# A change to a kernel

A Trainium2 kernel in raw Bass. Each change is traced through the code before it is run; then its result is given, and at the end why.

## The inputs

From the reference program:

~~~python
kernel_name = 'mk_decoder_preln_d2_seqx_r8_e7a213'
~~~

The reference program's inputs, by name, type and shape:

~~~text
x: float32 [2, 512, 128]
ctx_1024: float32 [2, 77, 128]
mask_BxSxS2_bk1: bool [2, 512, 77]
mask_Bx1x1xS2_if1: int32 [2, 1, 1, 77]
L0_attn_W_in: float32 [384, 128]
L0_attn_W_out: float32 [128, 128]
L0_attn_W_g1: float32 [128, 128]
L0_attn_W_g2: float32 [128, 128]
L0_attn_ln_w: float32 [128]
L0_xattn_Wq: float32 [128, 128]
L0_xattn_bq: float32 [128]
L0_xattn_Wk: float32 [128, 128]
L0_xattn_bk: float32 [128]
L0_xattn_Wv: float32 [128, 128]
L0_xattn_bv: float32 [128]
L0_xattn_Wo: float32 [128, 128]
L0_xattn_bo: float32 [128]
L0_ffn_Wr: float32 [128, 8]
L0_ffn_br: float32 [8]
L0_ffn_W1: float32 [8, 128, 256]
L0_ffn_W3: float32 [8, 128, 256]
L0_ffn_W2: float32 [8, 256, 128]
L1_attn_Wq: float32 [128, 128]
L1_attn_bq: float32 [128]
L1_attn_Wk: float32 [128, 128]
L1_attn_bk: float32 [128]
L1_attn_Wv: float32 [128, 128]
L1_attn_bv: float32 [128]
L1_xattn_Wq: float32 [128, 128]
L1_xattn_bq: float32 [128]
L1_xattn_Wk: float32 [128, 128]
L1_xattn_bk: float32 [128]
L1_xattn_Wv: float32 [128, 128]
L1_xattn_bv: float32 [128]
L1_xattn_Wo: float32 [128, 128]
L1_xattn_bo: float32 [128]
L1_ffn_Wr: float32 [128, 8]
L1_ffn_W1: float32 [8, 128, 512]
L1_ffn_b1: float32 [8, 512]
L1_ffn_W2: float32 [8, 512, 128]
L1_ffn_b2: float32 [8, 128]
~~~

## The kernel

This version passes the check below. Parts that the changes do not touch are left out, as marked.

~~~python
from collections import namedtuple
from contextlib import ExitStack
import numpy as np
import concourse.bass as bass
from concourse import mybir
ALU = mybir.AluOpType
ACT = mybir.ActivationFunctionType
AX = mybir.AxisListType
F32 = mybir.dt.float32
F32R = mybir.dt.float32r
BF16 = mybir.dt.bfloat16
U32 = mybir.dt.uint32
I32 = mybir.dt.int32
U8 = mybir.dt.uint8
B, S, D = 2, 512, 128
P = 128
TPB = S // P
NT = B * TPB
KEYS, H, HD = 77, 16, 8
HK = H * KEYS
NCH = -(-HK // P)
LASTR = HK - (NCH - 1) * P
NHC = 3
# ... lines 24 to 27 left out
CAP = int(S / E1 * 1.25)
LEVELS = 8
EPS = 1e-5
BIG = 1024.0
HEADS_OF_BANK = (5, 5, 6)
HEAD_BASE = (0, 5, 10)
PK = KEYS + 1
GH = 5
GROUPS = [(g * GH * HD, min(GH * HD, D - g * GH * HD)) for g in range(-(-H // GH))]
GROUP_COLS = [3 * n + P for _, n in GROUPS]
Q_WINDOWS, K_WINDOWS = (2, 0), (1, 3)
STACK_BANKS = {(0, 0): (3, 4, 6, 1), (0, 1): (5, 3, 4, 6), (1, 0): (3, 2, 1, 0), (1, 1): (5, 3, 4, 6)}
BY_DVE = (1, 3)
HLO = [min(P * c // KEYS, H - NHC) for c in range(NCH)]
XSCALE = float(HD) ** -0.5
ASCALE = float(D) ** -0.5
LN_X, LN_GLA, LN_X0, LN_F0, LN_ATT, LN_X1, LN_F1 = range(7)
LN_AT = {kb: n for n, kb in enumerate([
    (LN_X, 0), (LN_X, 1), (LN_GLA, 0), (LN_GLA, 1), (LN_X0, 0), (LN_X0, 1), (LN_F0, 0), (LN_F0, 1),
    (LN_ATT, 0), (LN_X1, 0), (LN_ATT, 1), (LN_X1, 1), (LN_F1, 0), (LN_F1, 1)])}
def norm_before(k, b):
    return max([n + 1 for (_, bb), n in LN_AT.items() if bb == b and n < LN_AT[k, b]], default=0)
LN_BEFORE = [[LN_AT[LN_X0, 1] + 1 + (i > 6) for i in range(NT + 2)],
             [LN_AT[LN_ATT, 1] + 1 + (i > 2) + (i > 6) for i in range(NT + 2)]]
UNITS = [(b, e) for b in range(B) for e in range(E0)]
LEVEL_BANK = ((5, 6), (7, 4))
VREP_BANK = (3, 1)
A_TILES = ((0,), (1, 3), (2,))
A_COLS = (S, S, 2 * P)
A_PLACE = {0: (0, 0), 1: (1, 0), 3: (1, 3 * P), 2: (2, 0)}
A_BANK = ((5, 5, 5, 5, 5, 5, 5), (5, 3, 4, 5, 6, 3, 5))
def columns(*parts):
    at, out = 0, {}
    for name, n in parts:
        out[name] = (at, n)
        at += n
    return out, at
EARLY, EARLY_N = columns(("win", 3 * D), ("wg1", D), ("wg2", D), ("wout", D), ("lnw", 1), ("ident", P))
GLA_MASK_N = LEVELS * P
WORK, WORK_N = columns(
# ... lines 68 to 75 left out
HALF, HALF_N = columns(("ident", P), ("below", P), ("ones", P), ("future", P), ("maskout", H * PK))
COPIES = 3
FILL_GLA = (10, 3, 4, 3, 4)
FILL_ROUTING = (8, 8, 4, 4)
WX = 1
def program(nc, x, early, glamask, work, half, padmask, keymask, keyrows, selection, ffn0, ffn1, out):
    ctx = ExitStack()
    with ctx:
        def sb(name, shape, dt=F32):
            return ctx.enter_context(nc.sbuf_tensor(name, shape, dt))
        X = sb("X", [P, NT, D])
        N = sb("N", [P, NT, D])
# ... lines 88 to 96 left out
        def wk(name, lo=0, n=None):
            at, size = WORK[name]
            return work_sb[:, at + lo:at + (size if n is None else lo + n)]
        def ea(name, lo=0, n=None):
            at, size = EARLY[name]
            return early_sb[:, at + lo:at + (size if n is None else lo + n)]
        def hf(name, rows=P):
            at, size = HALF[name]
            return half_sb[0:rows, at:at + size].bitcast(BF16)
        def arena(name, cols):
            offset = -(-nc.sbuf_base // 32) * 32
            return sb(name, [P, cols]), offset
# ... lines 109 to 177 left out
        bank = [ctx.enter_context(nc.psum_tensor(f"bank{i}", [P, 512], F32)) for i in range(8)]
# ... lines 179 to 184 left out
        k_hi k_lo k_pick k_stack q_mm q_hi q_lo q_pick q_stack_act q_stack_dve score score_free rmax probs_ready exp_ready pT pT_ready pv heads_r rsum_r hT hT_ready
        wo x_bias x_res
        r_mm logit top topi topf diff ediff one w1 w2 eq1 coef_p coef
        w_hi w_lo x_hi x_lo gu act hid down x_ffn act_free
# ... lines 189 to 191 left out
        s = namedtuple("Signals", names)(*[ctx.enter_context(nc.semaphore(n)) for n in names])
# ... lines 193 to 196 left out
        def total(level, b):
            if level == 0:
                return seq(decay, b)
            at = sum(NT * P >> i for i in range(1, level))
            n = S >> level
            return totals[:, at + b * n:at + (b + 1) * n]
        def window(g, w):
            f0, n = GROUPS[g]
            at = sum(GROUP_COLS[:g]) + w * n
            return pick[:, at:at + P]
# ... lines 207 to 226 left out
        def _(pool):
# ... lines 228 to 250 left out
            def values(l, b):
                pool.wait_ge(s.vr_kept, b + 1)
                m = wk("rowmask") if l == 0 else rowm1[:, b, :]
                m = m.rearrange("p (n one) -> p n one", one=1)
                pv = vrep_sb[:, b, :].rearrange("p (c l n) -> p c l n", c=NCH, l=2)[:, :, l, :]
                pool.tensor_tensor(
                    vblk[:, l, b, :, 0:HD].rearrange("p (c h) f -> p c h f", c=NCH),
                    pv.rearrange("p c (h f) -> p c h f", h=NHC),
                    m.broadcast_to([P, NCH * NHC, HD]).rearrange("p (c h) f -> p c h f", c=NCH), ALU.mult)
                pool.tensor_copy(vblk[:, l, b, :, HD:HD + 1], m).then_inc(s.vb_ready, 1)
# ... lines 261 to 279 left out
            def add_bias(l, b):
                pool.wait_ge(s.normed, LN_AT[LN_X1 if l else LN_X0, b] + 1)
                xs = X[:, b * TPB:(b + 1) * TPB, :]
                bo = wk("bo1" if l else "bo0").rearrange("p (one d) -> p one d", one=1).broadcast_to([P, TPB, D])
                pool.tensor_tensor(xs, xs, bo, ALU.add).then_inc(s.x_bias, 1)
            def attention(b):
                pool.wait_ge(s.a_max, b + 1)
                pool.partition_all_reduce(gmax[:, b:b + 1], amax[:, b, 3:4], P, bass.bass_isa.ReduceOp.max).then_inc(s.a_gmax, 1)
                pool.wait_ge(s.a_sum, b + 1)
                pool.partition_all_reduce(gsum[:, b:b + 1], asum[:, b, 3:4], P, bass.bass_isa.ReduceOp.add).then_inc(s.a_gsum, 1)
            def ones_row(b):
                pool.tensor_scalar(
                    qstack[b][:, :, :].rearrange("p g (j t) -> p (g j) t", j=TPB),
                    ident.rearrange("p (one t) -> p one t", one=1).broadcast_to([P, len(GROUPS) * TPB, P]),
                    0.0, 1.0, ALU.mult, ALU.add).then_inc(s.ones_row, 1)
# ... lines 295 to 303 left out
            for b in range(B):
                pool.wait_ge(s.x_hi, b + 1)
                pool.wait_ge(s.nT, LN_AT[LN_F0, b] + 1)
                pool.tensor_tensor(xlo[:, b, :], seq(nT, b), xhi[:, b, :], ALU.subtract).then_inc(s.x_lo, 1)
            attention(0)
# ... lines 309 to 326 left out
        def _(act):
            def ln_rstd(k, b):
                i = LN_AT[k, b]
                moments, logvar, rstd = moments2[:, i % 2], logvar2[:, i % 2], rstd2[:, i % 2]
                act.wait_ge(s.moments, i + 1)
                if i >= 2:
                    act.wait_ge(s.normed, i - 1)
                act.activation(logvar[:, :], moments[:, :, 1], ACT.Ln, bias=tiny[:, 0:1]).then_inc(s.logvar, 1)
                act.wait_ge(s.logvar, i + 1)
                act.activation(rstd[:, :], logvar[:, :], ACT.Exp, scale=-0.5).then_inc(s.rstd, 1)
            def ln_out(k, b, scale=1.0):
                act.wait_ge(s.turned, LN_AT[k, b] + 1)
                if k == LN_F0:
                    act.copy(xhi[:, b, :], bank[7][:, :]).then_inc(s.x_hi, 1)
                act.activation(seq(nT, b), bank[7][:, :], ACT.Copy, scale=scale).then_inc(s.nT, 1)
            act.wait_ge(s.setup, 1)
            act.preload_act_table_set("natural_log_exp_and_others")
            for b in range(B):
                ln_rstd(LN_X, b)
                ln_out(LN_X, b)
            for b in range(B):
# ... lines 348 to 366 left out
            for g, (f0, n) in enumerate(GROUPS):
                act.wait_ge(s.k_pick, g + 1)
                act.copy(kstack[0:3 * n, g, :], bank[2 * (g % 2)][0:3 * n, 0:nk]).then_inc(s.k_stack, 1)
            act.preload_act_table_set("natural_log_exp_and_others")
            for b in range(B):
                act.wait_ge(s.khat_T, b + 1)
                act.copy(seq(khat, b)[:, 0:3 * P], bank[2 * b][:, 0:3 * P]).then_inc(s.khat_ready, 1)
            for b in range(B):
                ln_rstd(LN_GLA, b)
                ln_out(LN_GLA, b, scale=ea("lnw"))
            def norm_hi(b):
                act.wait_ge(s.normed, LN_AT[LN_F1, b] + 1)
                act.copy(xhi[:, b, :], N[:, b * TPB:(b + 1) * TPB, :].rearrange("p j d -> p (j d)")).then_inc(s.n_hi, 1)
            def query(l, b):
                act.wait_ge(s.q_mm, 2 * l + b + 1)
                if 2 * l + b:
                    act.wait_ge(s.q_pick, len(GROUPS) * (2 * l + b))
                act.activation(qhi[:, :], bank[5][:, :], ACT.Identity, bias=wk(f"bq{l}")).then_inc(s.q_hi, 1)
            def stack(l, b, g):
                n = GROUPS[g][1]
                act.wait_ge(s.q_pick, len(GROUPS) * (2 * l + b) + g + 1)
                if l:
                    act.wait_ge(s.ones_row, b + 1)
                act.copy(qstack[b][0:3 * n, g, :], bank[STACK_BANKS[l, b][g]][0:3 * n, :]).then_inc(s.q_stack_act, 1)
            def attention(b, part):
                if part == 0:
                    act.wait_ge(s.a_qk, 2 * b + 1)
                    act.activation(seq(aqT, b), bank[A_BANK[b][0]][:, :], ACT.Identity, bias=wk("abq")).then_inc(s.a_q, 1)
                elif part == 1:
                    act.wait_ge(s.a_qk, 2 * b + 2)
                    act.activation(seq(akT, b), bank[A_BANK[b][1]][:, :], ACT.Identity, bias=wk("abk")).then_inc(s.a_k, 1)
                elif part < 5:
                    k = part - 2
                    act.wait_ge(s.a_score, 3 * b + k + 1)
                    act.copy(expo[:, b, k, 0:A_COLS[k]], bank[A_BANK[b][3 + k]][:, 0:A_COLS[k]]).then_inc(s.a_raw, 1)
                else:
                    act.wait_ge(s.a_gmax, b + 1)
                    act.mul(nmax[:, b:b + 1], gmax[:, b:b + 1], -ASCALE).then_inc(s.a_nmax, 1)
                    act.wait_ge(s.a_nmax, b + 1)
                    for k, n in enumerate(A_COLS):
                        act.activation(expo[:, b, k, 0:n], expo[:, b, k, 0:n], ACT.Exp, bias=nmax[:, b:b + 1],
                                       scale=ASCALE, accum_out=asum[:, b, k:k + 1]).then_inc(s.a_exp, 1)
            def router_exp(b):
                cf = coef[:, b * TPB:(b + 1) * TPB, :]
                act.wait_ge(s.b_shift, b + 1)
                act.activation(cf, cf, ACT.Exp).then_inc(s.b_exp, 1)
            def cross(l):
                for i in range(NT + 2):
                    if i == TPB:
                        stack(l, 1, 0)
                        stack(l, 1, 2)
                    if l == 0:
                        if i == 2:
                            ln_out(LN_X0, 1)
                        if i == 7:
                            ln_out(LN_F0, 0)
                    else:
                        if i == 0:
                            ln_out(LN_ATT, 1)
                            attention(1, 0)
                            attention(1, 1)
                        if i == 3:
                            ln_out(LN_X1, 1)
                        if i == 7:
                            ln_out(LN_F1, 0)
                        if i == 8:
                            norm_hi(0)
                    for k in range(3):
                        if k == 2 and i >= 2:
                            g = l * NT + i - 2
                            act.wait_ge(s.hT, g + 1)
                            act.activation(headsT[:, :], bank[7][:, 0:P], ACT.Identity, bias=wk(f"bv{l}")).then_inc(s.hT_ready, 1)
                        if 1 <= i <= NT:
                            g = l * NT + i - 1
                            if g and k == 0:
                                act.wait_ge(s.pv, g)
                            act.wait_ge(s.pT, 3 * g + k + 1)
                            pt = bank[3 + (3 * g + k) % 2]
                            if k < 2:
                                act.copy(ptT[:, 4 * k:4 * k + 4, :].rearrange("p c q -> p (c q)"), pt[:, :]).then_inc(s.pT_ready, 1)
                            else:
                                act.copy(ptT[:, 8, :], pt[:, 0:P])
                                act.copy(ptT[0:LASTR, 9, :], pt[0:LASTR, P:2 * P]).then_inc(s.pT_ready, 1)
                    if i == TPB - 1:
                        query(l, 1)
                    if (l, i) == (1, 1):
                        attention(1, 5)
                    if i < NT:
                        g = l * NT + i
                        act.wait_ge(s.probs_ready, 3 * g + 3)
                        act.activation(probs[:, g % 2, :], probs[:, g % 2, :], ACT.Exp, scale=XSCALE).then_inc(s.exp_ready, 1)
                    if l == 0:
                        if i == 0:
                            ln_rstd(LN_X0, 1)
                        if i == 5:
                            ln_rstd(LN_F0, 0)
                    if l == 1:
                        if i == 5:
                            ln_rstd(LN_F1, 0)
                        if i == 0:
                            for part in range(2, 5):
                                attention(1, part)
                        if i == 2:
                            ln_rstd(LN_X1, 1)
                        if i == 8:
                            router_exp(0)
            ln_rstd(LN_X0, 0)
            ln_out(LN_X0, 0)
            query(0, 0)
            stack(0, 0, 0)
            stack(0, 0, 2)
            cross(0)
            act.wait_ge(s.diff, 1)
            act.activation(two[:, 1, 0:TPB], two[:, 0, 0:TPB], ACT.Exp).then_inc(s.ediff, 1)
            for i in range(len(UNITS)):
                for u in range(C0 * i, C0 * i + C0):
                    act.wait_ge(s.gu, u + 1)
                    if u >= 2:
                        act.wait_ge(s.hid, u - 1)
                    act.activation(gact[:, u % 2, :], bank[2 * (u % 2)][:, :], ACT.Silu).then_inc(s.act, 1)
                    if (i, u % C0) == (E0 + 2, 0):
                        attention(0, 0)
                    if (i, u % C0) == (E0 + 2, 1):
                        attention(0, 1)
                    if (i, u % C0) == (E0 + 3, 0):
                        attention(0, 2)
                    if (i, u % C0) == (E0 + 3, 1):
                        attention(0, 3)
                    if (i, u % C0) == (E0 + 4, 0):
                        attention(0, 4)
                    if (i, u % C0) == (E0 + 6, 1):
                        ln_out(LN_X1, 0)
                    if (i, u % C0) == (E0 + 7, 1):
                        query(1, 0)
                if i == 0:
                    act.preload_act_table_set("natural_log_exp_and_others")
                    ln_rstd(LN_F0, 1)
                if i == 1:
                    ln_out(LN_F0, 1)
                if i == 2:
                    act.preload_act_table_set("natural_log_exp_and_others")
                    act.wait_ge(s.diff, 2)
                    act.activation(two[:, 1, TPB:NT], two[:, 0, TPB:NT], ACT.Exp).then_inc(s.ediff, 1)
                if i == E0:
                    act.preload_act_table_set("natural_log_exp_and_others")
                    ln_rstd(LN_ATT, 0)
                if i == E0 + 1:
                    ln_out(LN_ATT, 0)
                if i == E0 + 4:
                    act.preload_act_table_set("natural_log_exp_and_others")
                    attention(0, 5)
                if i == E0 + 5:
                    act.preload_act_table_set("natural_log_exp_and_others")
                    ln_rstd(LN_X1, 0)
            stack(1, 0, 0)
            stack(1, 0, 2)
            act.preload_act_table_set("natural_log_exp_and_others")
            ln_rstd(LN_ATT, 1)
            cross(1)
            def dispatched(b):
                for hf_ in range(2):
                    act.wait_ge(s.xd, 2 * b + hf_ + 1)
                    act.copy(xd[:, 4 * hf_:4 * hf_ + 4, b, :],
                             bank[hf_][:, 0:4 * CAP].rearrange("p (e c) -> p e c", e=4)).then_inc(s.xd_ready, 1)
            ln_rstd(LN_F1, 1)
            norm_hi(1)
            ln_out(LN_F1, 1)
            router_exp(1)
            dispatched(0)
            dispatched(1)
            for n in range(E1 * B):
                e, b = n // B, n % B
                act.wait_ge(s.dpT, n + 1)
                act.copy(dpT[:, b, e, :], bank[b][0:CAP, :]).then_inc(s.dpT_ready, 1)
        @block.vector
        def _(dve):
            def ln_moments(k, b, src):
                i = LN_AT[k, b]
                stats, moments = stats2[:, i % 2], moments2[:, i % 2]
                if i >= 2:
                    dve.wait_ge(s.normed, i - 1)
                for j in range(TPB):
                    last = dve.bn_stats(stats[:, j, :], src[:, b * TPB + j, :])
                last.then_inc(s.stats, 1)
                dve.wait_ge(s.stats, i + 1)
                for j in range(TPB):
                    last = dve.bn_aggr(moments[:, j, :], stats[:, j, :])
                last.then_inc(s.moments, 1)
            def ln_norm(k, b, src):
                i = LN_AT[k, b]
                moments, rstd = moments2[:, i % 2], rstd2[:, i % 2]
                dve.wait_ge(s.rstd, i + 1)
                if norm_before(k, b):
                    dve.wait_ge(s.turned, norm_before(k, b))
                for j in range(TPB):
                    last = dve.tensor_scalar(N[:, b * TPB + j, :], src[:, b * TPB + j, :], moments[:, j, 0:1],
                                             rstd[:, j:j + 1], ALU.subtract, ALU.mult)
                last.then_inc(s.normed, 1)
            def ln(k, b, src):
                ln_moments(k, b, src)
                ln_norm(k, b, src)
            dve.memset(tiny[:, :], EPS).then_inc(s.setup, 1)
            dve.wait_ge(s.x_in0, 16)
            ln(LN_X, 0, X)
            dve.wait_ge(s.x_in1, 16)
            ln(LN_X, 1, X)
            for b in range(B):
                dve.wait_ge(s.sigq, b + 1)
                dve.tensor_tensor(seq(qp, b), bank[0][:, :], seq(sig, b), ALU.mult).then_inc(s.q_ready, 1)
            dve.wait_ge(s.glam_in, 16)
            dve.wait_ge(s.A_zero, 1)
            for lv in range(LEVELS):
                for b in range(B):
                    i = B * lv + b
                    dve.wait_ge(s.level_mm, i + 1)
                    if lv == 0:
                        dve.wait_ge(s.f_ready, b + 1)
                        dve.tensor_tensor(seq(qp, b), seq(qp, b), seq(decay, b), ALU.mult).then_inc(s.qp_step, 1)
                    else:
                        seg = 1 << (lv - 1)
                        if lv >= 2:
                            dve.wait_ge(s.tot_step, B * (lv - 2) + b + 1)
                        dve.wait_ge(s.qp_step, i - B + 1)
                        qv = seq(qp, b).rearrange("p (n two g) -> p n two g", two=2, g=seg)[:, :, 1, :]
                        left = total(lv - 1, b).rearrange("p (n two) -> p n two", two=2)[:, :, 0]
                        left = left.rearrange("p (n one) -> p n one", one=1).broadcast_to([P, S // (2 * seg), seg])
                        dve.tensor_tensor(qv, qv, left, ALU.mult).then_inc(s.qp_step, 1)
                    if lv:
                        dve.wait_ge(s.level_kept, i - B + 1)
                    dve.copy_predicated(
                        seq(A, b).rearrange("p (j t) -> p j t", j=TPB),
                        tile(glam, lv).rearrange("p (one t) -> p one t", one=1).broadcast_to([P, TPB, P]).bitcast(U32),
                        bank[LEVEL_BANK[lv % 2][b]][:, :].rearrange("p (j t) -> p j t", j=TPB)).then_inc(s.level_kept, 1)
                if lv == 1:
                    dve.wait_ge(s.k_hi, 1)
                    for l in range(2):
                        cols = slice(l * B * PK, (l + 1) * B * PK)
                        last = dve.scalar_tensor_tensor(out=qlo[:, cols], in0=bank[2][:, cols], scalar=wk(f"bk{l}"), in1=qhi[:, cols],
                                                        op0=ALU.add, op1=ALU.subtract)
                    last.then_inc(s.k_lo, 1)
            for c in range(3):
                for b in range(B):
                    dve.wait_ge(s.upd, 3 * (b + 1))
                    u = bank[2 * b][:, c * P:(c + 1) * P]
                    if c == 0:
                        dve.tensor_copy(state[:, b, 0, :], u).then_inc(s.state_ready, 1)
                    else:
# ... lines 614 to 632 left out
            def query_rest(l, b):
                dve.wait_ge(s.q_hi, 2 * l + b + 1)
                dve.scalar_tensor_tensor(out=qlo[:, :], in0=bank[5][:, :], scalar=wk(f"bq{l}"), in1=qhi[:, :],
                                         op0=ALU.add, op1=ALU.subtract).then_inc(s.q_lo, 1)
            def stack(l, b):
                for g in BY_DVE:
                    n = GROUPS[g][1]
                    dve.wait_ge(s.q_pick, len(GROUPS) * (2 * l + b) + g + 1)
                    if l:
                        dve.wait_ge(s.ones_row, b + 1)
                    dve.tensor_copy(qstack[b][0:3 * n, g, :], bank[STACK_BANKS[l, b][g]][0:3 * n, :]).then_inc(s.q_stack_dve, 1)
            def gated(b):
                dve.wait_ge(s.o_ready, b + 1)
                dve.wait_ge(s.gate_ready, b + 1)
                dve.tensor_tensor(seq(og, b), bank[5 + b][:, :], seq(gate, b), ALU.mult).then_inc(s.og_ready, 1)
            def add_gla(b):
                dve.wait_ge(s.p_out, b + 1)
                xs = X[:, b * TPB:(b + 1) * TPB, :].rearrange("p j d -> p (j d)")
                dve.tensor_tensor(xs, xs, bank[2 * b][:, :], ALU.add).then_inc(s.x_gla, 1)
            gated(0)
            dve.wait_ge(s.og_ready, 1)
            ln_moments(LN_GLA, 0, ogv)
            gated(1)
            ln_norm(LN_GLA, 0, ogv)
            dve.wait_ge(s.og_ready, B)
            ln_moments(LN_GLA, 1, ogv)
            ln_norm(LN_GLA, 1, ogv)
            add_gla(0)
            dve.wait_ge(s.x_gla, 1)
            ln_moments(LN_X0, 0, X)
            ln_norm(LN_X0, 0, X)
            add_gla(1)
            query_rest(0, 0)
            stack(0, 0)
            def router(k, b):
                n = B * k + b
                tb = slice(b * TPB, (b + 1) * TPB)
                dve.wait_ge(s.r_mm, n + 1)
                lg = bank[5][:, 0:TPB * E0].rearrange("p (j e) -> p j e", j=TPB)
                if k == 0:
                    dve.tensor_tensor(logits[:, tb, :], lg, wk("br0").rearrange("p (one e) -> p one e", one=1).broadcast_to([P, TPB, E0]),
                                      ALU.add).then_inc(s.logit, 1)
                else:
                    dve.tensor_copy(logits[:, tb, :], lg).then_inc(s.logit, 1)
                dve.wait_ge(s.logit, n + 1)
                for j in range(TPB):
                    last = dve.max(top[:, b * TPB + j, :], logits[:, b * TPB + j, :])
                last.then_inc(s.top, 1)
                dve.wait_ge(s.top, n + 1)
                if k == 0:
                    dve.tensor_tensor(two[:, 0, tb], top[:, tb, 1], top[:, tb, 0], ALU.subtract).then_inc(s.diff, 1)
                else:
                    dve.tensor_tensor(coef[:, tb, :], logits[:, tb, :], top[:, tb, 0:1].broadcast_to([P, TPB, E1]),
                                      ALU.subtract).then_inc(s.b_shift, 1)
                for j in range(TPB):
                    last = dve.max_index(topi[:, b * TPB + j, :], top[:, b * TPB + j, :], logits[:, b * TPB + j, :])
                last.then_inc(s.topi, 1)
                dve.wait_ge(s.topi, n + 1)
                dve.tensor_copy(topf[:, tb, :], topi[:, tb, 0:2]).then_inc(s.topf, 1)
                dve.wait_ge(s.topf, n + 1)
                ex = wk("experts").rearrange("p (one e) -> p one e", one=1).broadcast_to([P, TPB, E0])
                for r in range(2):
                    last = dve.tensor_tensor(sel[:, r, tb, :], ex, topf[:, tb, r:r + 1].broadcast_to([P, TPB, E0]), ALU.is_equal)
                last.then_inc(s.eq1, 1)
                dve.wait_ge(s.eq1, n + 1)
            def softmax_two(b):
                tb = slice(b * TPB, (b + 1) * TPB)
                dve.wait_ge(s.ediff, b + 1)
                dve.tensor_scalar(two[:, 2, tb], two[:, 1, tb], 1.0, None, ALU.add).then_inc(s.one, 1)
                dve.wait_ge(s.one, b + 1)
                dve.reciprocal(two[:, 0, tb], two[:, 2, tb]).then_inc(s.w1, 1)
                dve.wait_ge(s.w1, b + 1)
                dve.tensor_tensor(two[:, 2, tb], two[:, 0, tb], two[:, 1, tb], ALU.mult).then_inc(s.w2, 1)
                dve.wait_ge(s.w2, b + 1)
                for r, w in ((0, 0), (1, 2)):
                    last = dve.tensor_tensor(sel[:, r, tb, :], sel[:, r, tb, :],
                                             two[:, w, tb].rearrange("p (j one) -> p j one", one=1).broadcast_to([P, TPB, E0]), ALU.mult)
                last.then_inc(s.coef_p, 1)
                dve.wait_ge(s.coef_p, b + 1)
                dve.tensor_tensor(coef[:, tb, :], sel[:, 0, tb, :], sel[:, 1, tb, :], ALU.add).then_inc(s.coef, 1)
            def chosen(b):
                tb = slice(b * TPB, (b + 1) * TPB)
                dve.tensor_tensor(selh[:, tb, :], sel[:, 0, tb, :], sel[:, 1, tb, :], ALU.add).then_inc(s.selh, 1)
            def softmax_all(b):
                tb = slice(b * TPB, (b + 1) * TPB)
                dve.wait_ge(s.b_exp, b + 1)
                dve.tensor_reduce(two[:, 0, tb], coef[:, tb, :], AX.X, ALU.add).then_inc(s.b_sum, 1)
                dve.wait_ge(s.b_sum, b + 1)
                dve.reciprocal(two[:, 1, tb], two[:, 0, tb]).then_inc(s.b_rec, 1)
                dve.wait_ge(s.b_rec, b + 1)
                dve.tensor_tensor(coef[:, tb, :], coef[:, tb, :], two[:, 1, tb].rearrange("p (j one) -> p j one", one=1).broadcast_to([P, TPB, E1]),
                                  ALU.mult).then_inc(s.b_prob, 1)
                dve.wait_ge(s.b_prob, b + 1)
                dve.wait_ge(s.pos, b + 1)
                dve.wait_ge(s.selh, b + 1)
                dve.scalar_tensor_tensor(out=slot[:, tb, :], in0=selh[:, tb, :], scalar=-BIG,
                                         in1=bank[5][:, 0:TPB * E1].rearrange("p (j e) -> p j e", j=TPB),
                                         op0=ALU.mult, op1=ALU.add).then_inc(s.slot, 1)
            def dispatch_rows(b, tiles):
                dve.wait_ge(s.slot, b + 1)
                for j in range(b * TPB + tiles[0], b * TPB + tiles[1]):
                    dve.tensor_tensor(disp[:, j, :, :],
                                      wk("slots").rearrange("p (one c) -> p one c", one=1).broadcast_to([P, E1, CAP]),
                                      slot[:, j, :].rearrange("p (e one) -> p e one", one=1).broadcast_to([P, E1, CAP]),
                                      ALU.is_equal).then_inc(s.disp, 1)
            def attention(b, part):
                if part == 0:
                    dve.wait_ge(s.a_v, b + 1)
                    dve.tensor_tensor(av_sb[:, b * TPB:(b + 1) * TPB, :], bank[A_BANK[b][2]][:, :].rearrange("p (j d) -> p j d", j=TPB),
                                      wk("abv").rearrange("p (one d) -> p one d", one=1).broadcast_to([P, TPB, D]),
                                      ALU.add).then_inc(s.av_ready, 1)
                elif part == 1:
                    for k, n in enumerate(A_COLS):
                        dve.wait_ge(s.a_raw, 3 * b + k + 1)
                        dve.tensor_reduce(amax[:, b, k:k + 1], expo[:, b, k, 0:n], AX.X, ALU.max).then_inc(s.a_pmax, 1)
                    dve.wait_ge(s.a_pmax, 3 * b + 3)
                    dve.tensor_reduce(amax[:, b, 3:4], amax[:, b, 0:3], AX.X, ALU.max).then_inc(s.a_max, 1)
                elif part == 2:
                    dve.wait_ge(s.a_exp, 3 * b + 3)
                    dve.tensor_reduce(asum[:, b, 3:4], asum[:, b, 0:3], AX.X, ALU.add).then_inc(s.a_sum, 1)
                else:
                    dve.wait_ge(s.a_gsum, b + 1)
                    dve.reciprocal(rtot[:, b:b + 1], gsum[:, b:b + 1]).then_inc(s.a_rtot, 1)
                    dve.wait_ge(s.a_rtot, b + 1)
                    dve.wait_ge(s.a_pv, b + 1)
                    xs = X[:, b * TPB:(b + 1) * TPB, :].rearrange("p j d -> p (j d)")
                    dve.scalar_tensor_tensor(out=xs, in0=bank[A_BANK[b][6]][:, :], scalar=rtot[:, b:b + 1], in1=xs,
                                             op0=ALU.mult, op1=ALU.add).then_inc(s.x_att, 1)
            def cross(l):
                for i in range(NT + 2):
                    if l == 1 and i == NT + 1:
                        softmax_all(0)
                        dispatch_rows(0, (0, 1))
                    if i == TPB:
                        stack(l, 1)
                    if i < NT:
                        g = l * NT + i
                        if g >= 2:
                            dve.wait_ge(s.pT, 3 * (g - 1))
                        for k, (n, h0) in enumerate(zip(HEADS_OF_BANK, HEAD_BASE)):
                            dve.wait_ge(s.score, 3 * g + k + 1)
                            sc = bank[k][:, 0:n * PK].rearrange("p (h k) -> p h k", h=n)[:, :, 0:KEYS]
                            dve.tensor_reduce(rowmax[:, h0:h0 + n], sc, AX.X, ALU.max).then_inc(s.rmax, 1)
                            dve.wait_ge(s.rmax, 3 * g + k + 1)
                            dve.tensor_tensor(
                                probs[:, g % 2, h0 * KEYS:(h0 + n) * KEYS].rearrange("p (h k) -> p h k", h=n), sc,
                                rowmax[:, h0:h0 + n].rearrange("p (h one) -> p h one", one=1).broadcast_to([P, n, KEYS]),
                                ALU.subtract).then_inc(s.probs_ready, 1)
                    if i == TPB - 1:
                        query_rest(l, 1)
                    if (l, i) == (1, NT):
                        router(1, 0)
                        chosen(0)
                    if 1 <= i <= NT:
                        g = l * NT + i - 1
                        dve.wait_ge(s.pv, g + 1)
                        pvv = bank[6][:, 0:H * (HD + 1)].rearrange("p (h f) -> p h f", h=H)
                        if g:
                            dve.wait_ge(s.heads_r, g)
                        dve.reciprocal(rsum[:, :], pvv[:, :, HD]).then_inc(s.rsum_r, 1)
                        dve.wait_ge(s.rsum_r, g + 1)
                        if g:
                            dve.wait_ge(s.hT, g)
                        dve.tensor_tensor(heads[:, :, :], pvv[:, :, 0:HD],
                                          rsum[:, :].rearrange("p (h one) -> p h one", one=1).broadcast_to([P, H, HD]),
                                          ALU.mult).then_inc(s.heads_r, 1)
                    if i >= 2:
                        g = l * NT + i - 2
                        dve.wait_ge(s.wo, g + 1)
                        dve.wait_ge(s.x_bias, B * l + (i - 2) // TPB + 1)
                        dve.tensor_tensor(X[:, i - 2, :], X[:, i - 2, :], bank[7][:, P:2 * P], ALU.add).then_inc(s.x_res, 1)
                    if l == 0:
                        if i == 0:
                            dve.wait_ge(s.x_gla, B)
                            ln_moments(LN_X0, 1, X)
                        if i == 1:
                            ln_norm(LN_X0, 1, X)
                        if i == 5:
                            dve.wait_ge(s.x_res, TPB)
                            ln_moments(LN_F0, 0, X)
                        if i == 6:
                            ln_norm(LN_F0, 0, X)
                        if i == 8:
                            router(0, 0)
                    else:
                        if i == 0:
                            attention(1, 0)
                            attention(1, 1)
                        if i == 1:
                            attention(1, 2)
                        if i == 2:
                            attention(1, 3)
                            dve.wait_ge(s.x_att, B)
                            ln(LN_X1, 1, X)
                        if i == 5:
                            dve.wait_ge(s.x_res, NT + TPB)
                            ln_moments(LN_F1, 0, X)
                        if i == 6:
                            ln_norm(LN_F1, 0, X)
            cross(0)
            softmax_two(0)
            dve.wait_ge(s.coef, 1)
            for i in range(len(UNITS) + 1):
                if i < len(UNITS):
                    for c in range(C0):
                        u = C0 * i + c
                        dve.wait_ge(s.act, u + 1)
                        if i >= 2:
                            dve.wait_ge(s.down, i - 1)
                        dve.tensor_tensor(hid[:, i % 2, c, :], bank[2 * (u % 2) + 1][:, :], gact[:, u % 2, :], ALU.mult).then_inc(s.hid, 1)
                if i >= 1:
                    b, e = UNITS[i - 1]
                    dve.wait_ge(s.down, i)
                    if i >= 2:
                        dve.wait_ge(s.x_ffn, i - 1)
                    for j in range(TPB):
                        t = b * TPB + j
                        last = dve.scalar_tensor_tensor(out=X[:, t, :], in0=bank[4][:, j * P:(j + 1) * P],
                                                        scalar=coef[:, t, e:e + 1], in1=X[:, t, :], op0=ALU.mult, op1=ALU.add)
                    last.then_inc(s.x_ffn, 1)
                if i == 0:
                    dve.wait_ge(s.x_res, NT)
                    ln(LN_F0, 1, X)
                if i == 2:
                    router(0, 1)
                if i == 3:
                    softmax_two(1)
                    dve.wait_ge(s.coef, B)
                if i == E0:
                    dve.wait_ge(s.x_ffn, E0)
                    ln_moments(LN_ATT, 0, X)
                    ln_norm(LN_ATT, 0, X)
                if i == E0 + 2:
                    attention(0, 0)
                if i == E0 + 4:
                    attention(0, 1)
                if i == E0 + 5:
                    attention(0, 2)
                    attention(0, 3)
                    dve.wait_ge(s.x_att, 1)
                    ln_moments(LN_X1, 0, X)
                if i == E0 + 5:
                    ln_norm(LN_X1, 0, X)
                if i == E0 + 7:
                    query_rest(1, 0)
            stack(1, 0)
            dve.wait_ge(s.x_ffn, len(UNITS))
            ln(LN_ATT, 1, X)
            cross(1)
            dve.wait_ge(s.x_res, 2 * NT)
            ln_moments(LN_F1, 1, X)
            dispatch_rows(0, (1, 2))
            ln_norm(LN_F1, 1, X)
            dispatch_rows(0, (2, TPB))
            router(1, 1)
            chosen(1)
            softmax_all(1)
            dispatch_rows(1, (0, TPB))
            for e in range(E1 + 1):
                if e < E1:
                    for c in range(C1):
                        q = e * C1 + c
                        dve.wait_ge(s.h_mm, q // 2 + 1)
                        if e >= 2 and c == 0:
                            dve.wait_ge(s.y_mm, B * (e - 1))
                        last = dve.tensor_scalar(h1[:, e % 2, c, :], bank[2 + c // 2][:, (c % 2) * B * CAP:(c % 2 + 1) * B * CAP],
                                                 wk("b1", q, 1), 0.0, ALU.add, ALU.max)
                        if c % 2:
                            last.then_inc(s.h_ready, 1)
                if e >= 1:
                    for b in range(B):
                        n = B * (e - 1) + b
                        dve.wait_ge(s.y_mm, n + 1)
                        if e - 1 >= 2:
                            dve.wait_ge(s.comb, e - 2)
                        dve.tensor_tensor(y1[:, (e - 1) % 2, b, :], bank[4 + b][0:CAP, 0:D],
                                          wk("b2", (e - 1) * D, D)[0:CAP, :], ALU.add).then_inc(s.y_ready, 1)
            for b in range(B):
                dve.wait_ge(s.comb, E1 + b)
                xs = X[:, b * TPB:(b + 1) * TPB, :].rearrange("p j d -> p (j d)")
                dve.tensor_tensor(xs, xs, bank[6 + b][:, :], ALU.add).then_inc(s.final, 1)
        @block.tensor
        def _(pe):
            def mm(o, l, r, start=True, stop=True, **kw):
                return pe.matmul(o, lhsT=l, rhs=r, start=start, stop=stop, **kw)
            def warm(n, o):
                for _ in range(n):
                    mm(o[:, 0:512], hf("ident"), half_sb[:, 0:512].bitcast(BF16))
            def ln(k, b, residuals=0):
                i = LN_AT[k, b]
                pe.wait_ge(s.normed, i + 1)
                if i:
                    pe.wait_ge(s.nT, i)
                if residuals:
                    pe.wait_ge(s.x_res, residuals)
                for j in range(TPB):
                    last = pe.transpose(bank[7][:, j * P:(j + 1) * P], N[:, b * TPB + j, :], ident)
                last.then_inc(s.turned, 1)
            def turned(k, b):
                pe.wait_ge(s.nT, LN_AT[k, b] + 1)
            pe.wait_ge(s.early_in, 16)
            ln(LN_X, 0)
            for b in range(B):
                turned(LN_X, b)
                if b:
                    pe.wait_ge(s.k_ready, b)
                mm(bank[1][:, :], ea("win", 2 * D, D), seq(nT, b)).then_inc(s.p_lg, 1)
                if b:
                    pe.wait_ge(s.q_ready, b)
                mm(bank[0][:, :], ea("win", D, D), seq(nT, b)).then_inc(s.p_q, 1)
                if b:
                    pe.wait_ge(s.g1_ready, b)
                mm(bank[2][:, :], ea("wg1"), seq(nT, b)).then_inc(s.p_g1, 1)
                if b == 0:
                    ln(LN_X, 1)
                if b:
                    pe.wait_ge(s.v_ready, b)
                for j in range(TPB):
                    last = mm(bank[3][:, j * P:(j + 1) * P], tile(nT, b * TPB + j), ea("win", 0, D))
                last.then_inc(s.p_v, 1)
                pe.wait_ge(s.g1_ready, b + 1)
                if b:
                    pe.wait_ge(s.gate_ready, b)
                for j in range(TPB):
                    last = mm(bank[4][:, j * P:(j + 1) * P], tile(g1T, b * TPB + j), ea("wg2"))
                last.then_inc(s.p_gate, 1)
            for lv in range(LEVELS):
                for b in range(B):
                    i = B * lv + b
                    if lv == 0:
                        pe.wait_ge(s.k_ready, b + 1)
                        pe.wait_ge(s.q_ready, b + 1)
                    else:
# ... lines 966 to 1027 left out
            for b in range(B):
                warm(FILL_GLA[b], bank[4])
                ln(LN_GLA, b)
                turned(LN_GLA, b)
                for j in range(TPB):
                    last = mm(bank[2 * b][:, j * P:(j + 1) * P], tile(nT, b * TPB + j), ea("wout"))
                last.then_inc(s.p_out, 1)
            def query(l, b):
                turned(LN_X1 if l else LN_X0, b)
                mm(bank[5][:, :], wk(f"wq{l}"), seq(nT, b)).then_inc(s.q_mm, 1)
            def stack(l, b):
                pe.wait_ge(s.q_lo, 2 * l + b + 1)
                for g in range(len(GROUPS)):
                    o = bank[STACK_BANKS[l, b][g]][:, :]
                    mm(o, window(g, Q_WINDOWS[0]), qhi[:, :], stop=False)
                    mm(o, window(g, Q_WINDOWS[1]), qlo[:, :], start=False).then_inc(s.q_pick, 1)
            def router(l, b):
                turned(LN_F1 if l else LN_F0, b)
                for j in range(TPB):
                    last = mm(bank[5][:, j * E0:(j + 1) * E0], tile(nT, b * TPB + j), wk(f"wr{l}"))
                last.then_inc(s.r_mm, 1)
            def attention(b, part):
                o = bank[A_BANK[b][part]]
                if part == 0:
                    turned(LN_ATT, b)
                    mm(o[:, :], wk("aq"), seq(nT, b)).then_inc(s.a_qk, 1)
                elif part == 1:
                    if b == 0:
                        pe.wait_ge(s.a_q, b + 1)
                    mm(o[:, :], wk("ak"), seq(nT, b)).then_inc(s.a_qk, 1)
                elif part == 2:
                    if b == 0:
                        pe.wait_ge(s.a_k, b + 1)
                    for j in range(TPB):
                        last = mm(o[:, j * P:(j + 1) * P], tile(nT, b * TPB + j), wk("av"))
                    last.then_inc(s.a_v, 1)
                elif part < 6:
                    k = part - 3
                    if k == 0:
                        pe.wait_ge(s.a_k, b + 1)
                        if b == 0:
                            pe.wait_ge(s.av_ready, b + 1)
                    elif b == 0:
                        pe.wait_ge(s.a_raw, 3 * b + k)
                    for kt in A_TILES[k]:
                        at, n, q0 = A_PLACE[kt][1], S - kt * P, b * S + kt * P
                        ok = o[:, at:at + n]
                        mm(ok[:, 0:P], tile(akT, b * TPB + kt), aqT[:, q0:q0 + P], stop=False)
                        last = mm(ok[:, 0:P], hf("ident"), hf("future"), start=False)
                        if n > P:
                            last = mm(ok[:, P:n], tile(akT, b * TPB + kt), aqT[:, q0 + P:q0 + n])
                    last.then_inc(s.a_score, 1)
                else:
                    pe.wait_ge(s.a_exp, 3 * b + 3)
                    pe.wait_ge(s.av_ready, b + 1)
                    for j in range(TPB):
                        for kt in range(j + 1):
                            k, at = A_PLACE[kt]
                            c = at + (j - kt) * P
                            last = mm(o[:, j * P:(j + 1) * P], expo[:, b, k, c:c + P], av_sb[:, b * TPB + kt, :],
                                      start=(kt == 0), stop=(kt == j))
                    last.then_inc(s.a_pv, 1)
            def cross(l):
                for i in range(NT + 2):
# ... lines 1092 to 1117 left out
                    if l == 0:
                        if i == 2:
                            ln(LN_X0, 1, done)
                        if i == 7:
                            ln(LN_F0, 0, done)
                        if i == 8:
                            router(0, 0)
                    else:
                        if i == 0:
                            warm(4, bank[5])
                            ln(LN_ATT, 1)
                            for part in range(6):
                                attention(1, part)
# ... lines 1131 to 1135 left out
                        if i == 3:
                            ln(LN_X1, 1, done)
                        if i == 7:
                            ln(LN_F1, 0, done)
                        if i == 8:
                            router(1, 0)
                    for k in range(3):
                        if k == 2 and i >= 2:
                            g = l * NT + i - 2
                            pe.wait_ge(s.heads_r, g + 1)
                            if g:
                                pe.wait_ge(s.x_res, g)
                            pe.wait_ge(s.nT, LN_BEFORE[l][i])
                            pe.transpose(bank[7][:, 0:P], heads[:, :, :].rearrange("p h f -> p (h f)"), ident).then_inc(s.hT, 1)
# ... lines 1150 to 1183 left out
            def positions(b):
                pe.wait_ge(s.selh, b + 1)
                for j in range(TPB):
                    for i in range(j + 1):
                        last = mm(bank[5][:, j * E1:(j + 1) * E1], hf("below") if i == j else hf("ones"), selh[:, b * TPB + i, :],
                                  start=(i == 0), stop=(i == j))
                last.then_inc(s.pos, 1)
            pe.wait_ge(s.x_gla, 1)
            warm(FILL_GLA[2], bank[4])
            ln(LN_X0, 0)
            warm(FILL_GLA[3], bank[4])
            query(0, 0)
# ... lines 1196 to 1204 left out
            for i in range(len(UNITS) + 1):
                if i < len(UNITS):
                    b, e = UNITS[i]
                    for c in range(C0):
# ... lines 1209 to 1221 left out
                        if (i, c) == (1, 1):
                            ln(LN_F0, 1, NT)
                        if (i, c) == (2, 1):
                            pe.wait_ge(s.logit, 1)
                            router(0, 1)
                        if (i, c) == (E0 + 1, 1):
                            ln(LN_ATT, 0)
                            pe.wait_ge(s.logit, 2)
                        if (i, c) == (E0 + 2, 0):
# ... lines 1231 to 1241 left out
                        if (i, c) == (E0 + 6, 1):
                            ln(LN_X1, 0)
                        if (i, c) == (E0 + 7, 1):
                            query(1, 0)
# ... lines 1246 to 1273 left out
            warm(FILL_ROUTING[0], bank[2])
            ln(LN_F1, 1, 2 * NT)
            warm(FILL_ROUTING[1], bank[2])
            router(1, 1)
            dispatch(0)
            warm(FILL_ROUTING[2], bank[2])
# ... lines 1280 to 1321 left out
def constants():
# ... lines 1323 to 1337 left out
    def put(name, a):
        at, n = HALF[name]
        half[:a.shape[0], at:at + n] = a
# ... lines 1341 to 1344 left out
    put("maskout", np.tile(-1e18 * np.eye(KEYS, PK), (1, H)))
# ... lines 1346 to 1350 left out
def kernel(**a):
# ... lines 1352 to 1357 left out
    def pack(index, total, values):
        out = np.zeros((P, total), np.float32)
        for name, (at, n) in index.items():
            out[:, at:at + n] = values[name]
        return out
# ... lines 1363 to 1365 left out
    ctxT = [np.tile(a["ctx_1024"][b].T, (1, 3)) for b in range(B)]
# ... lines 1367 to 1390 left out
    args = [nc.dram_tensor(f"in_{n}", v.shape, mybir.dt.from_np(v.dtype), kind="ExternalInput").ap() for n, v in arrays.items()]
    out = nc.dram_tensor("out", (B, S, D), F32, kind="ExternalOutput").ap()
# ... lines 1393 to 1396 left out
~~~

## The check

Each version is built for the chip and then run in the instruction-level simulator with its race detector on. The run must end, and the outputs must be finite and agree with the reference within bounds. A version can fail by a data race, a semaphore race, a deadlock, NaN or inf, wrong values, a read of memory that it has not written, or a refusal by the build. The simulator fills memory that was never written with NaN and refuses most reads of bytes that still belong to an earlier tile. The race detector takes semaphore waits and drains, with what follows from them, as order. Queue order serves between TensorE's matmuls and transposes, except in the row-tile case below; on another engine it does not order a compute instruction's write after an earlier compute instruction's read, whatever the distance. It also counts as data races, when nothing orders them, two engines on one PSUM bank and 32-partition quadrant, reads included; two matmuls from different row tiles of one tiling mode into one bank and quadrant; and two Pool instructions in which different Q7 cores both read or both write the same 16 partitions, the cores being counted from each operand's start partition. A wait on an engine's compute instruction covers its earlier compute instructions. Most reads of SBUF or PSUM bytes last written under another tensor's name are refused, padding included.

## Change 1, to the kernel above

~~~diff
--- before.py
+++ after.py
@@ -478,6 +478,7 @@
             cross(0)
             act.wait_ge(s.diff, 1)
             act.activation(two[:, 1, 0:TPB], two[:, 0, 0:TPB], ACT.Exp).then_inc(s.ediff, 1)
+            ln_rstd(LN_F0, 1)
             for i in range(len(UNITS)):
                 for u in range(C0 * i, C0 * i + C0):
                     act.wait_ge(s.gu, u + 1)
@@ -498,9 +499,6 @@
                         ln_out(LN_X1, 0)
                     if (i, u % C0) == (E0 + 7, 1):
                         query(1, 0)
-                if i == 0:
-                    act.preload_act_table_set("natural_log_exp_and_others")
-                    ln_rstd(LN_F0, 1)
                 if i == 1:
                     ln_out(LN_F0, 1)
                 if i == 2:
@@ -780,9 +778,10 @@
                                 ALU.subtract).then_inc(s.probs_ready, 1)
                     if i == TPB - 1:
                         query_rest(l, 1)
-                    if (l, i) == (1, NT):
-                        router(1, 0)
-                        chosen(0)
+                    if i == NT:
+                        router(l, 0)
+                        if l:
+                            chosen(0)
                     if 1 <= i <= NT:
                         g = l * NT + i - 1
                         dve.wait_ge(s.pv, g + 1)
@@ -812,8 +811,6 @@
                             ln_moments(LN_F0, 0, X)
                         if i == 6:
                             ln_norm(LN_F0, 0, X)
-                        if i == 8:
-                            router(0, 0)
                     else:
                         if i == 0:
                             attention(1, 0)
@@ -830,6 +827,8 @@
                         if i == 6:
                             ln_norm(LN_F1, 0, X)
             cross(0)
+            dve.wait_ge(s.x_res, NT)
+            ln_moments(LN_F0, 1, X)
             softmax_two(0)
             dve.wait_ge(s.coef, 1)
             for i in range(len(UNITS) + 1):
@@ -851,8 +850,7 @@
                                                         scalar=coef[:, t, e:e + 1], in1=X[:, t, :], op0=ALU.mult, op1=ALU.add)
                     last.then_inc(s.x_ffn, 1)
                 if i == 0:
-                    dve.wait_ge(s.x_res, NT)
-                    ln(LN_F0, 1, X)
+                    ln_norm(LN_F0, 1, X)
                 if i == 2:
                     router(0, 1)
                 if i == 3:
~~~

### Trace

**Step 1. The hunks in order.**
- ACT, after `cross(0)`: `ln_rstd(LN_F0, 1)` is added after the `ediff` Exp. It touches moments2, logvar2 and rstd2, and the signals moments, normed, logvar and rstd.
- ACT, end of unit 0: the table preload and the old `ln_rstd(LN_F0, 1)` go.
- DVE `cross`: `router(l, 0)` now runs at i = 8 for both layers, ahead of the reciprocal. `chosen(0)` stays for l = 1. It touches bank 5, logits, top, topi, topf, two and sel.
- DVE `cross`, l = 0: the router at the end of i = 8 goes.
- DVE, after `cross(0)`: `wait_ge(s.x_res, NT)` and `ln_moments(LN_F0, 1, X)` are added.
- DVE, end of unit 0: `x_res` wait plus `ln` becomes `ln_norm(LN_F0, 1, X)`.

**Step 2. Can the early router on DVE wait for ever?** In layer 0, n = 0, so it waits `r_mm` ≥ 1. PE issues that router at i = 8, before its `for k in range(3)` loop, after `turned(LN_F0, 0)`, which needs nT ≥ 7. ACT gives nT 7 in `ln_out(LN_F0, 0)` at the top of i = 7, from turned 7. PE gives turned 7 at i = 7 from normed 7, which DVE issued at i = 6.

PE must also finish its i = 7 loop. The printed part needs heads_r ≥ 6 and x_res ≥ 5. DVE gives heads_r g+1 = 7 and x_res 6 in its own i = 7, before the new router. ACT's i = 7 copies need PE transposes and Exp results of i = 6, all earlier. Nothing printed on this path needs heads_r 8 or x_res 7, which now follow the router. Parts of PE `cross` are left out. The printed placement of the router on PE is the same for both layers, and DVE's layer 1 order was already this one. No cycle appears.

**Step 3. Does bank 5 stay safe?** The router reads `bank[5][:, 0:TPB * E0]` after r_mm. Its earlier users in `cross(0)` are the query of i = 3 and stack group 0 of batch 1 (STACK_BANKS[0, 1][0] = 5), the latter read by ACT at i = 4. The r_mm matmul follows nT 7, an ACT increment later than that copy, so ACT's read is covered. PE's next printed write there, `router(0, 1)`, follows `pe.wait_ge(s.logit, 1)`. The read now happens sooner after the same matmul, so any later write is further away than before.

**Step 4. Router operands.** logits, top, topi, topf and sel for tiles 0..3 are first written by this call among the printed lines. Every internal read has its wait: logit 1, top 1, topi 1, topf 1, eq1 1. `two[:, 0, 0:4]` is read by ACT after diff ≥ 1. DVE rewrites it in `softmax_two(0)`, after ediff ≥ 1 and one ≥ 1. The constants br0 and experts lie in `work`, whose bq0 and bk DVE has used before. The heads and rsum operations that now follow share no bytes with the router, and they keep their pv, heads_r and hT waits.

**Step 5. Moments of LN_F0, batch 1.** LN_AT is 7, slot 1. DVE waits x_res ≥ 8; the eighth increment comes from i = 9 of `cross(0)`, just before. `ln_moments` waits normed ≥ 6, that is, LN 5, the preceding user of slot 1. That increment lies after LN 5's bn_aggr and on its tensor_scalar, so the old reads of stats2 and moments2 are complete. ACT's Ln read of moments 5 is covered through rstd 6, which ln_norm of LN 5 awaited. stats ≥ 8 then orders bn_aggr after bn_stats. The counts fit: LN 6 was number 7 on stats, moments and normed.

**Step 6. ACT's earlier `ln_rstd`.** It waits moments ≥ 8, then normed ≥ 6. logvar slot 1 and rstd slot 1 were last read in LN 5, before normed 6. logvar ≥ 8 orders Exp after Ln. Could ACT and DVE block each other? ACT issues ediff before waiting for moments. DVE issues moments before waiting for ediff, and needs only x_res 8, normed 6 and stats 8, all its own increments. diff came from the router at i = 8. Both proceed.

**Step 7. The removed preload.** Ln now follows Exp from `cross(0)`, where the active set is `natural_log_exp_and_others`. The Trainium skill's ScalarE page says this set holds exp and ln together. `cross(0)` uses Exp, Ln, Identity and Copy only. Silu came straight after the Exp previously too, and needs its own table. After unit 0 no Ln or Exp comes before unit 2's `act.preload_act_table_set`, which stays ahead of the Exp for ediff 2. At i = 1 `ln_out` uses Copy only, filler in every set. The removed preload leaves no function stranded.

**Step 8. Split moments and norm: is X unchanged between?** Between them DVE runs softmax_two(0) and the hid products of unit 0. x_ffn starts at i = 1 and touches batch 0 first. Pool's layer 1 `add_bias` for batch 1 waits normed ≥ LN_AT[LN_X1, 1] + 1 = 12. Batch 1 of X is thus the same for both halves. X's last writes (x_res 8) are covered by the new wait, which precedes ln_norm on the same queue. The moments read in ln_norm is covered by rstd ≥ 8, since ACT awaited moments 8. N batch 1 is guarded by turned ≥ norm_before = 6, and nothing else in that guard changed.

Does a later write to X race with the bn_stats read? The first batch 1 x_ffn follows many x_ffn waits on DVE, each covering earlier DVE instructions.

**Step 9. Consumers downstream.** PE's `ln(LN_F0, 1, NT)` at (1, 1) waits normed ≥ 8, given by DVE at the end of i = 0 as before. DVE needs rstd 8, which ACT now issues before unit 0, so there is no dependence on PE's unit 1. ACT's ln_out at i = 1 waits turned 8. The next norm, LN_ATT batch 0, has number 8 and slot 0, with its normed ≥ 7 wait intact. Signal numbering stays in order.

**Step 10. Weighing.** No fault was found. The riskiest new access is DVE's early slot 1 moments write, closed by `dve.wait_ge(s.normed, i - 1)` with i = 7. The riskiest wait is r_mm ahead of heads_r 8, closed by PE's router standing before its k loop. The omitted PE lines of `cross` leave a small doubt. The forecast is that the version passes.

Verdict before the run: it passes the check (chance of passing: 93 in 100).

### Result

The version passed the check.

## Why change 1 passed

A near version deadlocked:

~~~text
DeadlockException: Deadlock detected!
simulate(): machine quiescent with 7 timeline(s) still parked — deadlock:
  Core 0: ACT waits for DVE, DVE waits for ACT.
  Core 0: ACT is stuck at I-443 (EventSemaphore, just before kernel.py:334): moments (Sem111) is 7 and must be >= 8. DVE I-1399 (BNStatsAggregate, kernel.py:551) would add 1, but comes 103 instructions after I-1256, where DVE is stuck; 5 more instructions would add to it.
  Core 0: DVE is stuck at I-1256 (TensorTensor, kernel.py:839): act (Sem199) is 0 and must be >= 1. ACT I-448 (Activation, kernel.py:487) would add 1, but comes 4 instructions after I-443, where ACT is stuck; 31 more instructions would add to it.
[cut]
~~~

From that version to this one:

~~~diff
--- before.py
+++ after.py
@@ -828,4 +828,6 @@
                             ln_norm(LN_F1, 0, X)
             cross(0)
+            dve.wait_ge(s.x_res, NT)
+            ln_moments(LN_F0, 1, X)
             softmax_two(0)
             dve.wait_ge(s.coef, 1)
~~~

The change makes ACT run `ln_rstd(LN_F0, 1)` before unit 0. Its first wait is `moments` ≥ 8, since `LN_AT[LN_F0, 1]` is 7. ACT therefore reaches no Silu until DVE has issued those moments.

DVE's unit 0 product waits `act` ≥ 1, so the moments must precede it. The added `ln_moments(LN_F0, 1, X)` after `cross(0)` does this. Its waits are already met by DVE's own increments: `x_res` 8 and `normed` 6 come from `cross(0)`, `stats` 8 from its own `bn_stats`. It waits for nothing from ACT, and ACT issues `ediff` before waiting, so `softmax_two(0)` also proceeds.

The near version lacks exactly that call and its `x_res` wait. Its message shows ACT at `moments` 7, needing 8, and DVE at I-1256 with `act` 0, needing 1. The Activation that would raise `act`, I-448, stands behind ACT's I-443. The next DVE instruction to raise `moments`, I-1399, stands behind I-1256; by the code it is likely that of LN_ATT, batch 0.

The rule comes from code and message: each engine issues in order, so an increment behind an unmet wait never comes.

The trace in hindsight. The forecast was right. Step 6 decided it: "DVE issues moments before waiting for ediff", and ACT issues `ediff` before waiting for the moments. Step 10 names other places as riskiest, but step 6 had closed the cycle that the near run shows.

The recounts hold: LN_F0 of batch 1 is 7, slot 1, `normed` ≥ 6, `stats` ≥ 8, `x_res` 8 from i = 9. 

Step 2 rested partly on left-out PE lines of `cross`. Step 7's active table rests on printed lines: ACT's code from the preload before the `khat` copies through `cross(0)` is all shown. The pass settles step 2's doubt for the simulator; it says nothing of the chip's table loads.

To carry over. When a statistic's consumer moves ahead of a loop on one engine, check that its producer on the other engine also stands ahead of that loop's first wait on the consumer's engine, and that the producer's own waits are already met there.
